# Reordered start of batch 0's projection: chunk pieces, first layer-norm block and first-layer bias sums, with an added ScalarE wait

A Trainium2 kernel in raw Bass, reviewed for correctness before it was run.

## The reference

~~~python
import numpy as np
import jax
import jax.numpy as jnp
def _softmax(x, axis=-1):
    return jax.nn.softmax(x, axis=axis)
def _gelu(x):
    return jax.nn.gelu(x, approximate=True)
def _silu(x):
    return jax.nn.silu(x)
def _sigmoid(x):
    return jax.nn.sigmoid(x)
def _layernorm(x, axis=-1, eps=1e-05):
    m = jnp.mean(x, axis=axis, keepdims=True)
    v = jnp.var(x, axis=axis, keepdims=True)
    return (x - m) / jnp.sqrt(v + eps)
def _scatter_add(tgt, idx, src, axis=0):
    return tgt.at[idx].add(src)
def _segment_sum(src, seg, n):
    return jax.ops.segment_sum(src, seg, n)
kernel_name = 'mk_seq_postln_d1_jaxref_r4_c37fb6'
def setup_inputs(seed: int=0):
    np.random.seed(seed)
    _w = jnp.asarray
    def _L0_attn_setup():
        import jax, jax.numpy as jnp
        import numpy as np
        B, T, D, H, STRIDE, MLP = (2, 512, 256, 16, 8, 1024)
        HD = D // H
        EPS = 1e-05
        def _ln(x, g, b):
            m = x.mean(-1, keepdims=True)
            v = x.var(-1, keepdims=True)
            return (x - m) * jax.lax.rsqrt(v + EPS) * g + b
        key = jax.random.key(seed)
        ks = jax.random.split(key, 6)
        s = lambda k, shape: jax.random.normal(k, shape, jnp.float32) * 0.02
        return {'x': jax.random.normal(ks[0], (B, T, D), jnp.float32), 'w_in': s(ks[1], (3 * D, D)), 'b_in': jnp.zeros((3 * D,), jnp.float32), 'w_out': s(ks[2], (D, D)), 'b_out': jnp.zeros((D,), jnp.float32), 'w1': s(ks[3], (MLP, D)), 'b1': jnp.zeros((MLP,), jnp.float32), 'w2': s(ks[4], (D, MLP)), 'b2': jnp.zeros((D,), jnp.float32), 'ln1_g': jnp.ones((D,), jnp.float32), 'ln1_b': jnp.zeros((D,), jnp.float32), 'ln2_g': jnp.ones((D,), jnp.float32), 'ln2_b': jnp.zeros((D,), jnp.float32)}
    _L0_attn_in = _L0_attn_setup()
    def _L0_ffn_setup():
        import jax, jax.numpy as jnp
        import numpy as np
        B, S, D, F, E, R = (4, 512, 256, 1024, 8, 4)
        key = jax.random.key(seed)
        ks = jax.random.split(key, 8)
        s_in = 1.0 / np.sqrt(D)
        s_ff = 1.0 / np.sqrt(F)
        return {'hidden_states': jax.random.normal(ks[0], (B, S, D), jnp.float32), 'gate_W': jax.random.normal(ks[1], (E, D), jnp.float32) * s_in, 'gate_b': jnp.zeros((E,), jnp.float32), 'wi_W': jax.random.normal(ks[2], (F, D), jnp.float32) * s_in, 'wi_b': jnp.zeros((F,), jnp.float32), 'wo_W': jax.random.normal(ks[3], (D, F), jnp.float32) * s_ff, 'wo_b': jnp.zeros((D,), jnp.float32), 'lora_A': jax.random.normal(ks[4], (E, R, D), jnp.float32) * s_in, 'lora_B': jax.random.normal(ks[5], (E, F, R), jnp.float32) * 0.02}
    _L0_ffn_in = _L0_ffn_setup()
    _d = {'L0_attn_x': _L0_attn_in['x'], 'L0_attn_w_in': _L0_attn_in['w_in'], 'L0_attn_b_in': _L0_attn_in['b_in'], 'L0_attn_w_out': _L0_attn_in['w_out'], 'L0_attn_b_out': _L0_attn_in['b_out'], 'L0_attn_w1': _L0_attn_in['w1'], 'L0_attn_b1': _L0_attn_in['b1'], 'L0_attn_w2': _L0_attn_in['w2'], 'L0_attn_b2': _L0_attn_in['b2'], 'L0_attn_ln1_g': _L0_attn_in['ln1_g'], 'L0_attn_ln1_b': _L0_attn_in['ln1_b'], 'L0_attn_ln2_g': _L0_attn_in['ln2_g'], 'L0_attn_ln2_b': _L0_attn_in['ln2_b'], 'L0_ffn_gate_W': _L0_ffn_in['gate_W'], 'L0_ffn_gate_b': _L0_ffn_in['gate_b'], 'L0_ffn_wi_W': _L0_ffn_in['wi_W'], 'L0_ffn_wi_b': _L0_ffn_in['wi_b'], 'L0_ffn_wo_W': _L0_ffn_in['wo_W'], 'L0_ffn_wo_b': _L0_ffn_in['wo_b'], 'L0_ffn_lora_A': _L0_ffn_in['lora_A'], 'L0_ffn_lora_B': _L0_ffn_in['lora_B']}
    _x0 = _d['L0_attn_x']
    _d['L0_attn_x'] = jax.random.normal(jax.random.fold_in(jax.random.key(seed), 1), (4, 2048, 256), dtype=_x0.dtype)
    del _x0
    return _d
def reference(L0_attn_x, L0_attn_w_in, L0_attn_b_in, L0_attn_w_out, L0_attn_b_out, L0_attn_w1, L0_attn_b1, L0_attn_w2, L0_attn_b2, L0_attn_ln1_g, L0_attn_ln1_b, L0_attn_ln2_g, L0_attn_ln2_b, L0_ffn_gate_W, L0_ffn_gate_b, L0_ffn_wi_W, L0_ffn_wi_b, L0_ffn_wo_W, L0_ffn_wo_b, L0_ffn_lora_A, L0_ffn_lora_B):
    def _L0_attn_ref(x, w_in, b_in, w_out, b_out, w1, b1, w2, b2, ln1_g, ln1_b, ln2_g, ln2_b):
        import jax, jax.numpy as jnp
        import numpy as np
        B, T, D, H, STRIDE, MLP = (2, 512, 256, 16, 8, 1024)
        HD = D // H
        EPS = 1e-05
        def _ln(x, g, b):
            m = x.mean(-1, keepdims=True)
            v = x.var(-1, keepdims=True)
            return (x - m) * jax.lax.rsqrt(v + EPS) * g + b
        Bs, Ts, Ds = x.shape
        xn = _ln(x, ln1_g, ln1_b)
        qkv = xn @ w_in.T + b_in
        q, k, v = jnp.split(qkv, 3, axis=-1)
        to_heads = lambda t: t.reshape(Bs, Ts, H, HD).transpose(0, 2, 1, 3)
        q, k, v = (to_heads(q), to_heads(k), to_heads(v))
        scores = jnp.einsum('bhqd,bhkd->bhqk', q, k) / jnp.sqrt(jnp.float32(HD))
        idx = jnp.arange(Ts)
        allowed = (idx % STRIDE == 0)[:, None] | (idx[:, None] == idx[None, :])
        scores = jnp.where(allowed, scores, -jnp.inf)
        attn = jax.nn.softmax(scores, axis=-1)
        o = jnp.einsum('bhqk,bhkd->bhqd', attn, v)
        o = o.transpose(0, 2, 1, 3).reshape(Bs, Ts, Ds)
        o = o @ w_out.T + b_out
        x = x + o
        xn = _ln(x, ln2_g, ln2_b)
        h = jax.nn.gelu(xn @ w1.T + b1, approximate=False)
        x = x + (h @ w2.T + b2)
        return x
    def _L0_ffn_ref(hidden_states, gate_W, gate_b, wi_W, wi_b, wo_W, wo_b, lora_A, lora_B):
        import jax, jax.numpy as jnp
        import numpy as np
        B, S, D, F, E, R = (4, 512, 256, 1024, 8, 4)
        x = hidden_states
        logits = jnp.einsum('bsd,ed->bse', x, gate_W) + gate_b
        top1 = jnp.argmax(jax.nn.softmax(logits, axis=-1), axis=-1)
        base = jnp.einsum('bsd,fd->bsf', x, wi_W) + wi_b
        out = jnp.zeros_like(x)
        for i in range(lora_A.shape[0]):
            lora = jnp.einsum('bsr,fr->bsf', jnp.einsum('bsd,rd->bsr', x, lora_A[i]), lora_B[i])
            inter = jax.nn.relu(base + lora)
            expert_out = jnp.einsum('bsf,df->bsd', inter, wo_W) + wo_b
            mask = (top1 == i).astype(x.dtype)[..., None]
            out = out + mask * expert_out
        return out
    x = L0_attn_x
    x = _layernorm(x + _L0_attn_ref(x, L0_attn_w_in, L0_attn_b_in, L0_attn_w_out, L0_attn_b_out, L0_attn_w1, L0_attn_b1, L0_attn_w2, L0_attn_b2, L0_attn_ln1_g, L0_attn_ln1_b, L0_attn_ln2_g, L0_attn_ln2_b), axis=-1)
    x = _layernorm(x + _L0_ffn_ref(x, L0_ffn_gate_W, L0_ffn_gate_b, L0_ffn_wi_W, L0_ffn_wi_b, L0_ffn_wo_W, L0_ffn_wo_b, L0_ffn_lora_A, L0_ffn_lora_B), axis=-1)
    return x
_drawn_inputs = setup_inputs
def setup_inputs(seed=0):
    import zlib
    import numpy as np
    out = dict(_drawn_inputs(seed))
    spreads = {'L0_attn_b_in': (0.0, 0.531),
     'L0_attn_b_out': (0.0, 0.1),
     'L0_attn_b1': (0.0, 0.468),
     'L0_attn_b2': (0.0, 0.1),
     'L0_attn_ln1_g': (1.0, 0.6),
     'L0_attn_ln1_b': (0.0, 0.8),
     'L0_attn_ln2_g': (1.0, 0.6),
     'L0_attn_ln2_b': (0.0, 0.8),
     'L0_ffn_gate_b': (0.0, 0.8),
     'L0_ffn_wi_b': (0.0, 0.1),
     'L0_ffn_wo_b': (0.0, 0.1)}
    factors = {'L0_ffn_gate_W': 2.695}
    for name, (base, spread) in spreads.items():
        noise = np.random.default_rng([zlib.crc32(name.encode()), seed]).standard_normal(out[name].shape)
        drawn = base * np.exp(spread * noise) if base else spread * noise
        out[name] = jnp.asarray(drawn.astype(out[name].dtype))
    for name, factor in factors.items():
        out[name] = (out[name] * factor).astype(out[name].dtype)
    return out
~~~

## The kernel before

This version passed the check below.

Parts that the change does not touch are left out, as marked.

~~~python
from contextlib import ExitStack
import concourse.bass as bass
from concourse import mybir
F32 = mybir.dt.float32
F32R = mybir.dt.float32r
ALU = mybir.AluOpType
ACT = mybir.ActivationFunctionType
AX = mybir.AxisListType
P = 128
B, T, D = 4, 2048, 256
H, HD = 16, 16
STRIDE = 8
F = 1024
E, R = 8, 4
EPS = 1e-5
NT = T // P
KT = D // P
LAST = B - 1
FT = F // P
NQ = NT // STRIDE
QW = NQ * P
AT = 2
NA = NT // AT
AW = AT * P
XB = 4
CT = 4
NC = NT // CT
CW = CT * P
PAIRS = H // 2
PR = 2 * HD
VW = HD + 1
HROWS = 3 * HD
SROWS = HROWS + 2
HALF = P // 2
UNITS = 2 * NQ
PIECES = T // 512
MPP = NQ * PIECES
KK = NT // 2
STEPS_B = PAIRS * KK
SLOTS = 3
LEAD = MPP + MPP // 2
EARLY = LEAD
ER = E * R
UROWS = 3 * ER + 2
GW = 2 * (E + ER)
LAG = 2
RING = 3
ROWS = 3
NPICK = 12
FIRST, BIAS_AT, MEND, GROUPS = 6, 10, 14, 25
CHUNKS = [2, 3, 4, 5, 6, 7, 0, 1]
PLACE = {c: q for q, c in enumerate(CHUNKS)}
BLOCKS, PHASE = [], []
# ... lines 54 to 62 left out
BLOCK_OF = {s: k for k, s in enumerate(BLOCKS)}
ITEMS = FT * len(BLOCKS)
ROW_OF = [k % ROWS for k in range(len(BLOCKS) - 1)] + [(len(BLOCKS) - 3) % ROWS]
def blocks_of(what, b):
    return [k for k, s in enumerate(PHASE) if s == (what, b)]
def build_steps():
# ... lines 69 to 87 left out
    def piece(b, q, part):
        c = CHUNKS[q]
        if part == 0:
            if q + 1 < NA:
                put(("pb", b, CHUNKS[q + 1]))
            put(("pk", b, c))
            if q and CHUNKS[q - 1]:
                put(("stx", b, CHUNKS[q - 1]))
            elif q:
                put(("stq", b))
        elif part == 1:
            put(("pv", b, c, 0))
            put(("stk", b, c))
            if q + 2 < NA and (b or q != 2):
                put(("pa", b, CHUNKS[q + 2]))
            if c:
                put(("xc", b, c))
        else:
            if q + 1 < NA:
                put(("pt", b, CHUNKS[q + 1]))
            put(("pv", b, c, 1))
            put(("vx", b, c))
            if c == 0:
                put(("pq", b))
            if q and q + XB - 1 < NA:
                put(("ldx", b, CHUNKS[q + XB - 1]))
    def pieces(b):
        return [(b, q, part) for q in range(NA) for part in range(3)]
    def out_chain(b):
        return [[("ot", b, PAIRS - 1), ("os", b, PAIRS - 1)], [("ott", b)], [("opj", b)], [("stg", b)]]
    def after(k, f, at):
        if k < 0:
            return
        what = BLOCKS[k][0]
        if f == 2:
            put(("la", k))
        if what == "M" and f == at:
            put(("lb", k))
        if what == "F" and f in (3, 4):
            put(("lf", k, f - 3))
        if f == (at + 1 if what == "M" else 5):
            put(("st", k))
    def rows_in(k, f, at):
        if f == (3 if k == 1 else 0) and BLOCKS[k][0] == "M":
            put(("ld", k))
        if f == at and PHASE[k][0] != "tail" and k + 2 < len(BLOCKS) - 1 and BLOCKS[k + 2][0] == "F":
            put(("ld", k + 2))
    mine = [0]
    def mx(b):
        m = mine[0]
        if m < PAIRS * MPP:
            put(("mx", b, m // MPP, m % MPP))
            mine[0] += 1
            if m % MPP == MPP - 1:
                put(("ng", b, m // MPP))
    def projection(b):
        blocks = blocks_of("projection", b)
        todo = pieces(b)
        extra, weights = {}, {}
        if b == 0:
            k = blocks[0]
            now = {0: (5, 6, 7), 1: (8, 9)}
            for j in range(9):
                piece(*todo.pop(0))
                for g in now.get(j, ()):
                    put(("wt", g))
                for s in {5: [("l2a", k), ("bi", 0)], 6: [("l2b", k), ("bi", 1)],
                          8: [("tn", k, 0), ("pa", b, CHUNKS[4]), ("tn", k, 1)]}.get(j, []):
                    put(s)
            weights = {0: (10, 11), 1: (12, 13)}
            for g in range(MEND, GROUPS):
                weights[2 + g - MEND] = (g,)
            share = [3, 2, 3, 2, 3, 2]
            twos = (10, 12, 14, 16, 17, 19)
        else:
            k = blocks[1]
            for j, s in enumerate(out_chain(b - 1)):
                extra.setdefault(j, []).extend(s)
            for j, s in {3: [("l2l", k)], 5: [("l2a", k)], 6: [("l2b", k)]}.items():
                extra.setdefault(j, []).extend(s)
            share = [2] * 7 + [4] + [2] * 4
            twos = (16, 17, 24, 25, 32, 33)
        n = FT * len(blocks)
        ended = None
        for j in range(n):
            i = FT * blocks[0] + j
            k, f = i // FT, i % FT
            ready = k + 1
            usual = BLOCKS[ready][0] if not (b and j < FT) else None
            now = [todo.pop(0) for _ in range(min(share[j] if j < len(share) else 0, len(todo)))]
            put(("up", i, 0))
            put(("up", i, 1))
            pending.append(i)
            if now:
                piece(*now.pop(0))
            for g in weights.get(j, ()):
                put(("wt", g))
            if usual == "F" and f == 7:
                put(("pi", ready))
            down(0)
            if usual == "M" and f == 7:
                put(("tn", ready, 1))
            if j == n - 1:
                put(("sc", b, 0, 0))
                mx(b)
            down(1)
            put(("ev", i))
            if b and j == 7:
                put(("tn", ready, 0))
            if now:
                piece(*now.pop(0))
            if b and j == 7:
                put(("tn", ready, 1))
            while now:
                piece(*now.pop(0))
            for s in extra.get(j, []):
                put(s)
            if usual == "M":
                for s in {0 if j >= FT else 2: [("l2l", ready)], 3: [("l2a", ready)], 4: [("l2b", ready)],
                          6: [("tn", ready, 0)]}.get(f, []):
                    put(s)
            elif usual == "F":
                for s in {2: [("tn", ready, 0)], 3: [("tn", ready, 1), ("xw", ready)], 4: [("ga", ready)],
                          5: [("pick", ready, 0), ("pick", ready, 1)], 6: [("pick", ready, 2), ("pick", ready, 3)]}.get(f, []):
                    put(s)
            after(k - 1, f, 5)
            rows_in(k, f, 7)
            if ended is None and not todo:
                ended = j
            if ended is not None:
                if j == ended + 1:
                    put(("stx", b, CHUNKS[-1]))
                if j in (ended + 2, ended + 4, ended + 10):
                    put(("kld", b, (ended + 2, ended + 4, ended + 10).index(j)))
# ... lines 222 to 228 left out
    def attention(b):
# ... lines 230 to 256 left out
        def moves(s):
# ... lines 258 to 262 left out
            if b + 1 < B:
                if s == 6 * KK + 1:
                    for q in range(XB):
                        put(("ldx", b + 1, CHUNKS[q]))
                for at, one in ((53, ("pa", b + 1, CHUNKS[0])), (55, ("pb", b + 1, CHUNKS[0])), (58, ("pt", b + 1, CHUNKS[0])),
                                (60, ("pa", b + 1, CHUNKS[1]))):
                    if s == at:
                        put(one)
# ... lines 271 to 282 left out
        for quarter in range(4 * n):
# ... lines 284 to 302 left out
            elif part == 2:
                down(0)
                hook = dict(zip(at, ([("tn", ready, 0)], [("tn", ready, 1), ("xw", ready)], [("ga", ready)], [("pi", ready)]))).get(f, [])
                taken = bool(hook)
                if hook and hook[0][0] == "pi" and alone and alone[0][0][0] == "mt":
# ... lines 308 to 323 left out
    def tail(b):
        first, middle, third, last = blocks_of("tail", b)
        def items(k, extra, ended):
            for f in range(FT):
# ... lines 328 to 335 left out
                else:
                    put(("up", i, 1))
                    down(0)
                    if k == first and f == 7:
                        put(("tn", k + 1, 1))
                    down(1)
                put(("ev", i))
                for s in extra.get(f, []):
                    put(s)
                after(ended, f, 4)
        chain = out_chain(b)
        items(first, {0: [("l2l", middle)] + chain[0], 1: chain[1], 2: chain[2], 3: chain[3], 4: [("l2a", middle)],
                      5: [("ld", middle), ("l2b", middle)], 6: [("tn", middle, 0)]}, first - 1)
        items(middle, {0: [("ld", third)], 3: [("tn", third, 0)], 4: [("tn", third, 1), ("xw", third)], 5: [("ga", third)],
                       6: [("pick", third, 0), ("pick", third, 1)], 7: [("pick", third, 2), ("pick", third, 3)]}, first)
        items(third, {1: [("la", middle)], 3: [("lb", middle)], 4: [("tn", last, 0)], 5: [("tn", last, 1), ("xw", last)],
                      6: [("ga", last), ("pick", last, 0), ("pick", last, 1)], 7: [("pick", last, 2), ("pick", last, 3)]}, -1)
        items(last, {}, third)
# ... lines 354 to 359 left out
        for h in range(2):
            put(("fb", h))
    put(("ldx", 0, CHUNKS[0]))
    put(("lw", 0))
    put(("ldx", 0, CHUNKS[1]))
    put(("lw", 1))
    put(("ldx", 0, CHUNKS[2]))
    put(("ldx", 0, CHUNKS[3]))
    put(("lw", 2))
    put(("pa", 0, CHUNKS[0]))
    put(("pb", 0, CHUNKS[0]))
    put(("pt", 0, CHUNKS[0]))
    put(("pa", 0, CHUNKS[1]))
    put(("setup",))
    for b in range(B):
# ... lines 375 to 379 left out
STEPS = build_steps()
COUNT = {}
_kinds = {}
for _s in STEPS:
    _kinds[_s[0]] = _kinds.get(_s[0], 0) + 1
    assert _s not in COUNT, _s
    COUNT[_s] = _kinds[_s[0]]
# ... lines 387 to 391 left out
LN, LN_STEPS = {}, []
for _s in STEPS:
    if _s[0] in ("l2a", "la"):
        LN[_s] = len(LN)
        LN_STEPS.append(_s)
NORMED, FINAL = {}, {}
for _s in STEPS:
    if _s[0] == "l2b" or (_s[0] == "lb" and BLOCKS[_s[1]][0] == "M"):
        NORMED[_s] = CT * (len(NORMED) + 1)
    elif _s[0] == "lf":
        FINAL[_s[1:]] = AT * (len(FINAL) + 1)
IN, MX, OUT, UP, DOWN, KQ = 3, 2, 4, 5, 6, 2
ALONE = ("tn", "ga", "pi", "mt", "ot", "ott", "opj")
def bank_of(k):
    if k < FIRST:
        return (2, 0, 1, 3, 4, 5)[k]
    if k < MEND:
        return OUT + k % 4 if k < BIAS_AT else DOWN + k % 2
    return OUT
BANK, EARLIER = {}, {}
_latest = {}
_beside = False
for _s in STEPS:
# ... lines 415 to 422 left out
    elif _w in ALONE:
        _banks = [UP if _beside else OUT]
    elif _w == "pt":
        _banks = [IN]
    elif _w in ("pk", "pq"):
        _banks = [KQ]
    elif _w == "pv":
        _banks = [_s[3]]
    elif _w == "mx":
# ... lines 432 to 452 left out
for _s in STEPS:
    if _s[0] == "stx":
        if not at_first(*_s[1:]):
            _k = sum(_n) % 2
# ... lines 457 to 460 left out
        XS_STORE[_s[1:]] = (_k, 16 * _m[_k])
    if _s[0] == "ldx":
        _k = PLACE[_s[2]] % XB
        _l[_k] += 1
        XLOAD[_s[1:]] = (_k, 16 * _l[_k])
ROW_STORE, ROW_LOAD, ROW_FREE = {}, {}, {}
# ... lines 467 to 477 left out
KCP, KCP_AT = [0] * SLOTS, {}
# ... lines 479 to 483 left out
KCP = [_n // B for _n in KCP]
COLS, BIN_DONE, CVB = 1, 8, 15
A_SETUP = 25
# ... lines 487 to 492 left out
SG = setup_groups()
assert len(SG) == GROUPS
def casts(k):
    return k + 1 + (2 <= k < 5)
def lows(k):
    if k < FIRST:
        return BIN_DONE + (1, 2, 5, 3, 4, 9)[k]
    return D_FIRST + min(k, GROUPS - 3) - FIRST + 1 + 9 * (k >= BIAS_AT) + 5 * (k >= GROUPS - 3)
D_FIRST = lows(FIRST - 1)
D_SETUP = lows(GROUPS - 1)
def attention_ffn_kernel(nc, x, w_in, b_in, w_out, b_out, w1, b1, w2, b2, ln1_g, ln1_b, ln2_g, ln2_b,
                         gate_W, gate_b, wi_W, wi_b, wo_W, wo_b, lora_A, lora_B, out):
    ctx = ExitStack()
    with ctx:
# ... lines 507 to 518 left out
        def sem(name):
            return ctx.enter_context(nc.semaphore(name))
# ... lines 521 to 572 left out
        SLOT = 9216
# ... lines 574 to 606 left out
        ps = ctx.enter_context(nc.psum_tensor("ps", [P, 8, 512], F32))
        x1_d = nc.dram_tensor("x1_d", [B, P, NQ, STRIDE, D], F32, kind="Internal").ap()
        xs_d = nc.dram_tensor("xs_d", [B, P, NQ, STRIDE, D], F32, kind="Internal").ap()
        y_d = nc.dram_tensor("y_d", [B, P, NQ, STRIDE, D], F32, kind="Internal").ap()
        k_d = nc.dram_tensor("k_d", [H, HROWS, T], F32, kind="Internal").ap()
        q_d = nc.dram_tensor("q_d", [H, HROWS, QW], F32, kind="Internal").ap()
        ones_d = nc.dram_tensor("ones_d", [2, T], F32, kind="Internal").ap()
# ... lines 614 to 666 left out
        def _(sp):
# ... lines 668 to 691 left out
            def step(what, *a):
                b = a[0] if a else None
                if what == "lw":
                    load_weights(b)
                elif what == "ldx":
                    c = a[1]
                    q = PLACE[c]
                    if q >= XB:
                        k, n = XS_STORE[(b, CHUNKS[q - XB])]
                        sp.wait_ge(xsst[k], n)
                    elif b:
                        sp.wait_ge(score_done, N("sc", b - 1, 5, KK - 1))
                    k, n = XLOAD[(b, c)]
                    sp.dma_start(xin[k][:], x_v[b, :, :, c, :]).then_inc(xld[k], 16)
                elif what == "stk":
                    c = a[1]
                    n = N("pk", b, c)
                    sp.wait_ge(kh_done, KT * n)
                    sp.wait_ge(kl_done, KT * n)
# ... lines 711 to 718 left out
                elif what == "stq":
# ... lines 720 to 722 left out
                    for m in range(KT):
                        for blk, part in enumerate((0, 0, 1)):
                            sp.dma_start(q_d[PAIRS * m:PAIRS * (m + 1), HD * blk:HD * (blk + 1), :], qstage[m][:, part, :].bitcast(F32)).then_inc(stq, 16)
                elif what == "stx":
                    c = a[1]
                    if not at_first(b, c):
                        sp.wait_ge(x1_done, N("stx", b, c))
                        k, n = X1_STORE[(b, c)]
                        sp.dma_start(x1_d[b, :, :, c, :], x1o[k][:]).then_inc(x1st[k], 16)
                    sp.wait_ge(xs_done, N("stx", b, c))
                    k, n = XS_STORE[(b, c)]
                    sp.dma_start(xs_d[b, :, :, c, :], xin[k][:]).then_inc(xsst[k], 16)
                elif what == "kld":
                    p = a[1]
                    i = p % SLOTS
                    if p == 0:
                        n = N("pk", b, CHUNKS[-1])
                        for j in range(2):
                            sp.wait_ge(stw[j], 48 * KT * (n // 2))
                        sp.wait_ge(stq, 48 * KT * N("pq", b))
                        sp.wait_ge(vmm_done, N("vx", b, CHUNKS[-1]))
                        if b == 0:
                            sp.wait_ge(onesw, 16)
# ... lines 746 to 775 left out
                elif what == "l2l":
# ... lines 777 to 783 left out
                    m = N("l2l", a[0])
                    sp.wait_ge(turn_done, N("tn", before("l2a", a[0])[1], 1))
                    if m == 1:
                        sp.wait_ge(xs_done, 2)
# ... lines 788 to 833 left out
        def _(pool):
# ... lines 835 to 843 left out
            def step(what, *a):
                b = a[0] if a else None
                if what == "pa":
                    n = N("pa", b, a[1])
                    i = (n - 1) % 2
                    pool.wait_ge(avare_done, n)
                    nc.gpsimd.tensor_tensor(arstd[:, i, :], avare[:, i, :], mhalf[:, 0:AT], ALU.pow).then_inc(arstd_done, 1)
                elif what == "xc":
                    c = a[1]
                    n = N("xc", b, c)
                    x_c = xin[PLACE[c] % XB]
                    if n > 4:
# ... lines 856 to 860 left out
                    if n == 1:
                        pool.wait_ge(d_setup, D_FIRST)
                    x1 = tiles_of(x1in[:])[:, :, c % 2, :] if at_first(b, c) else x1o[(n - 1) % 2][:]
                    nc.gpsimd.tensor_tensor(x1, x_c[:], crow[:, None, :].to_broadcast([P, AT, D]), ALU.add
                                            ).then_inc(xc_done, 1)
                    pool.wait_ge(anorm_done, AT * N("pb", b, c))
                    pool.wait_ge(xc_done, n)
                    if n == 1:
                        pool.wait_ge(wload[11], 16)
                    nc.gpsimd.tensor_tensor(x_c[:], x_c[:], brow[:, None, :].to_broadcast([P, AT, D]), ALU.add).then_inc(xb_done, 1)
                elif what == "vx" and a[1]:
                    c = a[1]
                    n = N("xc", b, c)
                    x_c = xin[PLACE[c] % XB]
                    pool.wait_ge(x1_done, n)
# ... lines 876 to 890 left out
                elif what == "opj":
# ... lines 892 to 895 left out
                    nc.gpsimd.tensor_tensor(xg[:], xg[:], x1, ALU.add).then_inc(xsg_done, 1)
                elif what in ("l2a", "la"):
                    k = LN[(what, a[0])]
                    pool.wait_ge(vare_done, k + 1)
# ... lines 900 to 911 left out
                elif what == "xw":
                    if N("xw", a[0]) == 1:
                        pool.wait_ge(wload[12], 32)
                    pool.wait_ge(turn_done, N("tn", a[0], 1))
                    y = rows[ROW_OF[a[0]]]
                    nc.gpsimd.tensor_tensor(y[:], y[:], wob[:, None, :].to_broadcast([P, CT, D]), ALU.add).then_inc(xw_done, 1)
# ... lines 918 to 924 left out
        def _(act):
            def group(k):
# ... lines 927 to 934 left out
                    elif what == "qk":
                        act.wait_ge(d_setup, COLS)
                        nc.scalar.activation(wa[0][:, i, 0:512], bank, ACT.Copy, scale=cols[:, G1 + i:G1 + i + 1]
                                             ).then_inc(a_setup, 1)
# ... lines 939 to 956 left out
            def setup():
                for k in range(FIRST - 1):
                    group(k)
                act.wait_ge(d_setup, BIN_DONE)
            def step(what, *a):
                b = a[0] if a else None
                if what == "setup":
                    setup()
                elif what == "wt":
                    group(b)
                elif what == "pt":
                    n = N("pt", b, a[1])
                    act.wait_ge(ta_done, n)
                    if PLACE[a[1]] >= 2:
# ... lines 971 to 973 left out
                    nc.scalar.activation(xt[(n - 1) % 2][0][:].rearrange("p k n -> p (k n)"), ps[:, IN, :],
                                         ACT.Copy).then_inc(tah_done, 1)
                elif what == "pk":
                    n = N("pk", b, a[1])
                    i = (n - 1) % 2
                    act.wait_ge(kmm_done, n)
# ... lines 980 to 983 left out
                    for m in range(KT):
                        nc.scalar.activation(kst[i][:, m, :], ps[:, KQ, AW * m:AW * (m + 1)],
                                             ACT.Identity, bias=cols[:, BIN + KT + m:BIN + KT + m + 1]).then_inc(kh_done, 1)
                elif what == "vx":
                    c = a[1]
                    act.wait_ge(vmm_done, N("vx", b, c))
                    if b and PLACE[c] == 0:
                        act.wait_ge(av_done, N("at", b - 1, PAIRS - 1, KK - 1))
# ... lines 992 to 1013 left out
                    act.wait_ge(oturn_done, n)
                    if n > 1:
                        act.wait_ge(otok_done, NQ * (n - 1))
                    nc.scalar.activation(osum[:], ps[:, BANK[(what, *a)], 0:NQ * P].rearrange(
                        "p (t i e v) -> p t i e v", t=NQ, i=2, e=2)[:, :, :, :, 0:VW], ACT.Copy).then_inc(otc_done, 1)
                elif what == "sc":
                    n = N("sc", *a)
                    act.wait_ge(score_done, n)
                    if a[1:] == (0, 0):
                        act.wait_ge(turn_done, N("tn", BLOCK_OF[("M", b, 3)], 1))
                    elif a[1:] == (0, 1):
                        if b:
                            act.wait_ge(oproj_done, b)
                    else:
                        act.wait_ge(av_done, n - 2)
                    nc.scalar.activation(prob[(n - 1) % 2][:].rearrange("p e i q -> p (e i q)"),
                                         ps[:, 0:2, :].rearrange("p a n -> p (a n)"), ACT.Exp).then_inc(exp_done, 1)
                elif what == "tn":
                    k, part = a
                    act.wait_ge(turn_done, N("tn", k, part))
                    if k >= 2 and part == 0:
                        act.wait_ge(up_done, FT * (k - 1))
                    nc.scalar.activation(turned[k % 2][0][:, part, :], ps[:, BANK[(what, *a)], :], ACT.Copy).then_inc(turnh_done, 1)
                elif what == "ott":
                    act.wait_ge(ott_done, N("ott", b))
                    if b:
                        act.wait_ge(oproj_done, b)
                    act.wait_ge(av_done, N("at", b, PAIRS - 1, KK - 1))
                    nc.scalar.activation(ot[0][:].rearrange("p k q -> p (k q)"), ps[:, BANK[(what, *a)], :], ACT.Copy).then_inc(oth_done, 1)
                elif what == "ga":
                    n = N("ga", a[0])
                    act.wait_ge(gate_done, n)
                    if n > 1:
                        act.wait_ge(pick_done, NPICK * (n - 1))
                    nc.scalar.activation(gcopy[:], ps[:, BANK[(what, *a)], 0:CT * GW].rearrange("p (t g) -> p t g", t=CT), ACT.Copy
                                         ).then_inc(gatec_done, 1)
                elif what == "pi":
                    n = N("pi", a[0])
                    act.wait_ge(pickt_done, n)
                    if n > 1:
                        act.wait_ge(up_done, FT * (before("pi", a[0])[1] + 1))
                    nc.scalar.activation(ust[:], ps[0:UROWS, BANK[(what, *a)], :], ACT.Copy).then_inc(ust_done, 1)
                elif what == "up" and a[1] == 1:
                    i = a[0]
                    act.wait_ge(up_done, i + 1)
                    if i >= 2:
                        act.wait_ge(lo_done, i - 1)
                    if BLOCKS[i // FT][0] == "M":
                        f = i % FT
                        nc.scalar.activation(gel[i % 2][:], ps[:, UP, :], ACT.Gelu, bias=cols[:, B1C + f:B1C + f + 1]).then_inc(act_done, 1)
                    else:
                        nc.scalar.activation(gel[i % 2][:], ps[:, UP, :], ACT.Relu).then_inc(act_done, 1)
                elif what == "ev":
                    i = a[0]
                    act.wait_ge(act_done, i + 1)
                    if i >= RING:
                        act.wait_ge(down_done, i - RING + 1)
                    nc.scalar.activation(hid[i % RING][0][:], gel[i % 2][:], ACT.Copy).then_inc(hi_done, 1)
            for s in STEPS:
                step(*s)
        @block.vector
        def _(dve):
            chain = [0]
            def link(ins, hold=True):
                chain[0] += 1
                ins.then_inc(d_setup, 1)
                if hold:
                    dve.wait_ge(d_setup, chain[0])
            def setup():
                dve.wait_ge(p_ident, 2)
                dve.wait_ge(vturn, 1)
                link(nc.vector.tensor_copy(cols[:, 0:18], ps[:, 7, 0:18]))
                assert chain[0] == COLS
                dve.wait_ge(wload[0], 16)
                dve.wait_ge(wload[2], 32)
                for m in range(6):
                    link(nc.vector.tensor_tensor_reduce(out=junk[:], in0=nwin[:, m, :], in1=lnb[:, 0, :], scale=1.0, scalar=0.0,
                                                        op0=ALU.mult, op1=ALU.add, accum_out=cols[:, BINS + m:BINS + m + 1]))
                link(nc.vector.tensor_tensor(cols[:, BIN:BIN + 6], cols[:, BIN:BIN + 6], cols[:, BINS:BINS + 6], ALU.add))
                assert chain[0] == BIN_DONE
                for k in (0, 1, 3, 4, 2):
                    group(k)
                dve.wait_ge(p_const, 2 + E)
                for k in range(KT):
                    link(nc.vector.tensor_scalar(cvb[:, k, :], vals[:, 0:P], cols[:, BIN + 4 + k:BIN + 5 + k], None, ALU.mult))
                assert chain[0] == CVB
                link(nc.vector.tensor_scalar(cols[:, QB:QB + KT], cols[:, BIN:BIN + KT], float(HD) ** -0.5, None, ALU.mult))
            def biases(half):
                if half == 0:
                    dve.wait_ge(wload[4], 16)
                    dve.wait_ge(wload[10], 16)
# ... lines 1105 to 1119 left out
            def group(k):
# ... lines 1121 to 1148 left out
                elif what == "ga":
# ... lines 1150 to 1152 left out
                    lora()
                assert chain[0] == lows(k), (k, chain[0], lows(k))
            def ln_a(k, y):
                j = k % 2
# ... lines 1157 to 1159 left out
                if k >= 2:
# ... lines 1161 to 1163 left out
                    else:
                        dve.wait_ge(norm_done, NORMED[("l2b" if what == "l2a" else "lb", blk)])
                for i in range(CT):
                    nc.vector.bn_aggr(mv[:, j, i, :], stats[:, j, i, :]).then_inc(aggr_done, 1)
# ... lines 1168 to 1209 left out
            def step(what, *a):
# ... lines 1211 to 1213 left out
                elif what == "wt":
                    group(b)
                elif what == "bi":
                    biases(b)
                elif what == "pa":
                    c = a[1]
                    n = N("pa", b, c)
                    i = (n - 1) % 2
                    k, v = XLOAD[(b, c)]
# ... lines 1223 to 1229 left out
                    nc.vector.tensor_scalar(avare[:, i, :], amv[:, i, :, 1], EPS, None, ALU.add).then_inc(avare_done, 1)
                elif what == "pb":
                    c = a[1]
                    n = N("pb", b, c)
                    i = (n - 1) % 2
                    dve.wait_ge(arstd_done, n)
                    if n > 1:
                        dve.wait_ge(ta_done, n - 1)
                    for t in range(AT):
                        nc.vector.tensor_scalar(xn[t][:], xin[PLACE[c] % XB][:, t, :], amv[:, i, t, 0:1], arstd[:, i, t:t + 1],
                                                ALU.subtract, ALU.mult).then_inc(anorm_done, 1)
                elif what == "pt":
                    n = N("pt", b, a[1])
                    t = xt[(n - 1) % 2]
                    dve.wait_ge(tah_done, n)
                    nc.vector.tensor_tensor(t[1][:].rearrange("p k n -> p (k n)"), ps[:, IN, :],
                                            t[0][:].rearrange("p k n -> p (k n)"), ALU.subtract).then_inc(tal_done, 1)
                elif what == "pk":
                    n = N("pk", b, a[1])
                    i = (n - 1) % 2
                    for m in range(KT):
                        dve.wait_ge(kh_done, KT * n)
                        nc.vector.scalar_tensor_tensor(
                            out=kst[i][:, KT + m, :], in0=ps[:, KQ, AW * m:AW * (m + 1)],
                            scalar=cols[:, BIN + KT + m:BIN + KT + m + 1], in1=kst[i][:, m, :],
                            op0=ALU.add, op1=ALU.subtract).then_inc(kl_done, 1)
                elif what == "vx" and a[1]:
                    c = a[1]
                    n = N("xc", b, c)
                    x1 = tiles_of(x1in[:])[:, :, c % 2, :] if at_first(b, c) else x1o[(n - 1) % 2][:]
                    dve.wait_ge(xc_done, n)
                    dve.wait_ge(vcp_done, N("vx", b, c))
                    nc.vector.tensor_tensor(x1, x1, ps[:, 0:2, D:2 * D], ALU.add).then_inc(x1_done, 1)
                elif what == "pq":
# ... lines 1264 to 1322 left out
                elif what == "opj":
# ... lines 1324 to 1326 left out
                    nc.vector.tensor_tensor(x1, x1g[:], ps[:, BANK[(what, *a)], :].rearrange("p (t d) -> p t d", t=NQ), ALU.add
                                            ).then_inc(x1g_done, 1)
                elif what == "l2a":
                    if a[0]:
                        dve.wait_ge(x1ld, 16 * N("l2l", *a))
                    else:
                        dve.wait_ge(x1_done, 2)
                    if PHASE[a[0]][0] == "tail":
                        dve.wait_ge(x1g_done, N("opj", LAST))
                    ln_a(LN[("l2a", *a)], x1in)
                elif what == "l2b":
                    if a[0] == 0:
                        dve.wait_ge(xs_done, 2)
                    if PHASE[a[0]][0] == "tail":
                        dve.wait_ge(xsg_done, N("opj", LAST))
                    ln_b(LN[("l2a", *a)], x1in)
                elif what == "tn":
                    k, part = a
                    dve.wait_ge(turnh_done, N("tn", k, part))
                    nc.vector.tensor_tensor(turned[k % 2][1][:, part, :], ps[:, BANK[(what, *a)], :], turned[k % 2][0][:, part, :],
                                            ALU.subtract).then_inc(turnl_done, 1)
# ... lines 1348 to 1393 left out
        def _(pe):
# ... lines 1395 to 1399 left out
            def group(k):
# ... lines 1401 to 1421 left out
                    elif what == "crow":
                        pe.wait_ge(d_setup, CVB)
                        for m in range(KT):
                            last = mm(o[:, 0:D], cvb[:, m, :], wof[:, m, :], start=m == 0, stop=m == 1)
# ... lines 1426 to 1441 left out
                    elif what == "bst":
                        pe.wait_ge(d_setup, lows(GROUPS - 3))
                        for m in range(4):
                            last = turn(P * m, lbs[:, 4 * i + m, :], n=UROWS)
# ... lines 1446 to 1452 left out
            def bank_free(*s):
                for what, *a in EARLIER.get(s, []):
                    if what == "wt":
                        pe.wait_ge(a_setup, casts(a[0]))
                        pe.wait_ge(d_setup, lows(a[0]))
                    elif what == "pt":
                        pe.wait_ge(tal_done, N(what, *a))
                    elif what == "pk":
                        pe.wait_ge(kl_done, KT * N(what, *a))
                    elif what == "pq":
                        pe.wait_ge(qf_done, KT * N(what, *a))
                    elif what == "pv":
                        pe.wait_ge(vcp_done, N("vx", a[0], a[1]))
                        if a[1]:
                            pe.wait_ge(x1_done, N("xc", a[0], a[1]))
                    elif what == "mx":
                        pe.wait_ge(maxr_done, N(what, *a))
# ... lines 1470 to 1475 left out
                    elif what == "dn":
                        pe.wait_ge(sum_done, 2 * (a[0] // FT) + a[1] + 1)
                    elif what == "tn":
                        pe.wait_ge(turnl_done, N(what, *a))
                    elif what == "mt":
# ... lines 1481 to 1491 left out
            def step(what, *a):
# ... lines 1493 to 1497 left out
                if what == "wt":
                    if FIRST <= b < BIAS_AT and bank_of(b) < FIRST:
                        pe.wait_ge(d_setup, lows(bank_of(b)))
                    group(b)
                    return
# ... lines 1503 to 1510 left out
                elif what == "pk":
                    n = N("pk", b, a[1])
                    t = xt[(n - 1) % 2]
                    if n == 1:
                        pe.wait_ge(a_setup, casts(1))
                        pe.wait_ge(d_setup, lows(1))
                    pe.wait_ge(tal_done, n)
                    for m in range(KT):
# ... lines 1519 to 1522 left out
                elif what == "pv":
                    c, i = a[1:]
                    t = xt[(N("pk", b, c) - 1) % 2]
                    if N("pv", b, c, i) == 1:
                        pe.wait_ge(a_setup, casts(4))
                        pe.wait_ge(d_setup, lows(2))
                    n = 2 * D if c else D
                    for k in range(KT):
# ... lines 1531 to 1596 left out
                elif what == "tn":
                    k, part = a
                    if BLOCKS[k][0] == "M":
                        y = x1in
                        pe.wait_ge(norm_done, NORMED[("l2b", k)])
                    elif k in ROW_LOAD:
                        i, v = ROW_LOAD[k]
# ... lines 1604 to 1611 left out
                elif what == "ga":
                    k = a[0]
                    if N("ga", k) == 1:
                        pe.wait_ge(a_setup, A_SETUP)
                        pe.wait_ge(d_setup, D_SETUP)
                    pe.wait_ge(turnl_done, N("tn", k, 1))
                    t = turned[k % 2]
                    for i in range(CT):
# ... lines 1620 to 1629 left out
                elif what == "up":
# ... lines 1631 to 1633 left out
                    if a == (0, 0):
                        pe.wait_ge(a_setup, casts(BIAS_AT - 1))
                        pe.wait_ge(d_setup, lows(BIAS_AT - 1))
                    if f == 0:
                        pe.wait_ge(turnl_done, N("tn", blk, k))
                    last = three(ps[:, UP, :], [t[:, k, P * f:P * f + P] for t in wup[w]], [t[:, k, :] for t in turned[blk % 2]],
                                 k == 0, w == "M" and k == KT - 1)
# ... lines 1641 to 1657 left out
_INS = ["L0_attn_x", "L0_attn_w_in", "L0_attn_b_in", "L0_attn_w_out", "L0_attn_b_out", "L0_attn_w1", "L0_attn_b1",
# ... lines 1659 to 1661 left out
def kernel(**inputs):
# ... lines 1663 to 1667 left out
    for name in _INS:
        a = _np.ascontiguousarray(inputs[name])
        arrays[f"in_{name}"] = a
        args.append(nc.dram_tensor(f"in_{name}", a.shape, mybir.dt.from_np(a.dtype), kind="ExternalInput").ap())
    args.append(nc.dram_tensor("out_0", (B, T, D), F32, kind="ExternalOutput").ap())
# ... lines 1673 to 1676 left out
~~~

## The change

The change gets the first MLP block of batch 0 to its up-projection sooner. The last four of the nine opening projection pieces are written out by hand, so that the layer norm of block 0 and its two `tn` turns are no longer held up by the `b1` bias sums on VectorE. Those sums (`bi` 0 and 1) now run after the turns, while TensorE starts on `up`. ScalarE waits for them explicitly before its first Gelu, and `pa` of chunk 6 follows them.

~~~diff
--- before.py
+++ after.py
@@ -146,15 +146,19 @@
         extra, weights = {}, {}
         if b == 0:
             k = blocks[0]
             now = {0: (5, 6, 7), 1: (8, 9)}
-            for j in range(9):
+            for j in range(5):
                 piece(*todo.pop(0))
                 for g in now.get(j, ()):
                     put(("wt", g))
-                for s in {5: [("l2a", k), ("bi", 0)], 6: [("l2b", k), ("bi", 1)],
-                          8: [("tn", k, 0), ("pa", b, CHUNKS[4]), ("tn", k, 1)]}.get(j, []):
-                    put(s)
+            del todo[:4]
+            c, d = CHUNKS[1], CHUNKS[2]
+            for s in (("pt", b, d), ("pb", b, CHUNKS[3]), ("pv", b, c, 1), ("vx", b, c), ("ldx", b, CHUNKS[4]), ("l2a", k),
+                      ("pk", b, d), ("stx", b, c), ("pv", b, d, 0), ("stk", b, d), ("pt", b, CHUNKS[3]), ("xc", b, d),
+                      ("l2b", k), ("pv", b, d, 1), ("vx", b, d), ("ldx", b, CHUNKS[5]), ("tn", k, 0), ("tn", k, 1),
+                      ("bi", 0), ("bi", 1), ("pa", b, CHUNKS[4])):
+                put(s)
             weights = {0: (10, 11), 1: (12, 13)}
             for g in range(MEND, GROUPS):
                 weights[2 + g - MEND] = (g,)
             share = [3, 2, 3, 2, 3, 2]
@@ -1055,8 +1059,10 @@
                     nc.scalar.activation(ust[:], ps[0:UROWS, BANK[(what, *a)], :], ACT.Copy).then_inc(ust_done, 1)
                 elif what == "up" and a[1] == 1:
                     i = a[0]
                     act.wait_ge(up_done, i + 1)
+                    if i == 0:
+                        act.wait_ge(d_setup, lows(BIAS_AT - 1) + 9)
                     if i >= 2:
                         act.wait_ge(lo_done, i - 1)
                     if BLOCKS[i // FT][0] == "M":
                         f = i % FT
~~~

## The check

The check is the build for the chip, then a run in the instruction-level simulator with its race detector on. The run must end, and the outputs must be finite and agree with the reference within bounds. The ways it can end:

A. it passes
B. a data race: two accesses to the same memory (SBUF, PSUM or DRAM) that nothing orders, a PSUM bank conflict among them
C. a semaphore race: a wait that different increments can meet, or an increment or clear that is not ordered with a wait and can change what the wait sees
D. deadlock or hang: instructions wait on each other for ever, whether the build finds the cycle, the simulator stops, or the run times out
E. NaN or inf turns up in an output or on the way
F. wrong values: finite, but they differ from the reference by more than the check allows
G. a read of memory that was never written or still holds another tile's data, or an access out of bounds
H. the build refuses the kernel: no space, an operand or instruction that the hardware rules do not allow, or a check of the builder such as low-precision accumulation
I. the chip stops the program with an error

## The review, before the run

**Step set.** `pieces(0)` 5 to 8 are (1,2), (2,0), (2,1) and (2,2), and `del todo[:4]` drops exactly those after five have been emitted. With `c, d = 3, 4`, expanding `piece` by hand gives:
- pt 4, pv(3,1), vx 3, ldx 6
- pb 5, pk 4, stx 3
- pv(4,0), stk 4, xc 4
- pt 5, pv(4,1), vx 4, ldx 7

Adding l2a, l2b, bi 0/1, tn 0/1 and pa 6 gives the new tuple. Nothing is missing or doubled, so `assert _s not in COUNT` holds. The order within each kind is unchanged, so every `N(...)`, `LN`, `NORMED`, `XLOAD` and `XS_STORE` value stays the same.

**Which engine streams change.**
- TensorE: pt4, pv31, pk4, pv40, pt5, pv41, tn0, tn1, as before. The `EARLIER` bank waits are therefore the same.
- ScalarE: pt4, vx3, pk4, pt5, vx4, tn0, tn1, as before, plus the new wait.
- GpSimd: vx3, l2a, xc4, vx4, pa6, as before.
- SP: ldx6, stx3, stk4, ldx7, as before.
- VectorE is the only stream reordered: pt4, pb5, vx3, l2a, pk4, pt5, l2b, vx4, tn0, tn1, bi0, bi1, pa6.

**Deadlock on VectorE.**
- pb 5 waits `arstd_done` 4, from pa 5, which is already issued. It also waits `ta_done` 3, from PE pt 4, which needs only pb 4 and pt 3.
- pt 5 now precedes l2b. It waits `tah_done` 4, hence PE pt 5 behind pk 4 and pv(4,0). Those need `tal_done` 3, `kl_done` of chunk 3, `vcp_done` 2 and `x1_done` 2, all produced earlier. None needs l2b.
- l2b needs `xs_done` 2 and GpSimd's l2a, which follow from vx 3 and l2a.
- vx 4 needs `xc_done` 3 and ScalarE vx 4, behind pt 5. Neither waits on l2b.
- tn 0 needs `norm_done` 4 from l2b. tn 1 reuses the bank after `turnl_done` 1.

No cycle appears.

**Bias columns.** Gelu reads `cols[:, B1C + f...]`. Formerly the order came through bi, `turnl_done` and `up_done`. That path is gone, and `act.wait_ge(d_setup, lows(BIAS_AT - 1) + 9)` replaces it.
- `lows(9)` is D_FIRST+4 and `lows(10)` is D_FIRST+14.
- Group 10 adds one link, so the biases end at D_FIRST+13, which is the awaited value.
- Groups 5 to 9 precede bi and group 10 follows it, so `assert chain[0] == lows(k)` still holds.
- VectorE alone raises `d_setup`, so no other increment can meet the wait. VectorE needs nothing from Gelu 0 to reach that value.
- Later Gelus follow in ScalarE order.

**Double buffers.**
- `xn` is rewritten by pb 5 only after `ta_done` 3.
- `amv`/`arstd` slot 0 is reused by pa 6, still after pb 4.
- `xt[1]` is reused by pt 5 through ScalarE's unchanged wait.
- `x1in` is normalised in place only after GpSimd has read it (`xs_done` 2).

**Least trusted place.** The bias sums read staged `w1` and a layer-norm row and write a scratch output, and they now run after `tn` has written `turned[0]`. If a hidden layout overlays staged `w1` or the scratch on `turned[0]`, the sums or the low halves would be wrong.

The old order limits this only in part. ScalarE's tn 0 was already unordered with bi 1 there, because it needed only l2b. An overlay on `gel` or `hid` is covered by the new wait. GpSimd work after pa 6, and SP work after stk 5, still follow bi. Between stk 4 and stk 5 the visible SP steps only reload `xin` or store. No visible line suggests an overlay on `turned[0]`.

**Numerics.** Operations, dtypes and accumulation order are unchanged.

Chances: A 0.76, B 0.08, C 0.01, D 0.03, E 0.01, F 0.08, G 0.02, H 0.01, I 0.00.

Forecast: A

## The result

The version passed the check. It also gave the right result on a Trainium2 chip.

## An earlier try

An earlier version of this change failed with a data race:

~~~text
RaceCondition: Single-core race (core 0)
WRITE(gel0_105) without proper synchronization with prior op WRITE(junk_150) which is DVE instruction #90, but this WRITE is only synchronized with DVE instructions through #83.
Prior Instruction I-5628 : DVE TENSOR_TENSOR_REDUCE wait:S[d_setup]>=24 out=[dt.float32@junk_150_set:[[256, 128], [1, 256]], dt.float32@cols_69_set+27:[[64, 128], [1, 1]]] in=[dt.float32@nw1_142_set+768:[[2048, 128], [1, 256]], dt.float32@lnb_143_set+256:[[512, 128], [1, 256]], 0, 1] isa_opcode=174 verify=True op_name=TENSOR_TENSOR_REDUCE rd1_en=True subdim=0 shape=CustomDveShape.TTSS imm2=0.0 row=1 perf_max=0 stateful=False 
Current Instruction I-2403 : ACT Activation wait:S[up_done]>=1 out=[dt.float32@gel0_105_set:[[512, 128], [1, 512]]] in=[dt.float32@ps_set+2560:[[4096, 128], [1, 512]], dt.float32@cols_69_set+10:[[64, 128], [1, 1]], 1, 0] func=ActivationFunctionType.Gelu  update:S[act_done]++1
Current Instruction Traceback:
  File 
~~~

From that version to this one:

~~~diff
--- before.py
+++ after.py
@@ -1054,18 +1054,20 @@
                 elif what == "pi":
                     n = N("pi", a[0])
                     act.wait_ge(pickt_done, n)
                     if n > 1:
                         act.wait_ge(up_done, FT * (before("pi", a[0])[1] + 1))
                     nc.scalar.activation(ust[:], ps[0:UROWS, BANK[(what, *a)], :], ACT.Copy).then_inc(ust_done, 1)
                 elif what == "up" and a[1] == 1:
                     i = a[0]
                     act.wait_ge(up_done, i + 1)
+                    if i == 0:
+                        act.wait_ge(d_setup, lows(BIAS_AT - 1) + 9)
                     if i >= 2:
                         act.wait_ge(lo_done, i - 1)
                     if BLOCKS[i // FT][0] == "M":
                         f = i % FT
                         nc.scalar.activation(gel[i % 2][:], ps[:, UP, :], ACT.Gelu, bias=cols[:, B1C + f:B1C + f + 1]).then_inc(act_done, 1)
                     else:
                         nc.scalar.activation(gel[i % 2][:], ps[:, UP, :], ACT.Relu).then_inc(act_done, 1)
                 elif what == "ev":
                     i = a[0]
~~~

## Which parts matter

Each of these was run through the same check:

- the change without its part at lines 150 to 150 (from `for j in range(9):`) of the kernel before: was refused by the build ("AssertionError: ('pt', 0, 4) /   line 389, in <module>: assert _s not in COUNT, _s")
- the change without its part at lines 154 to 156 (from `for s in {5: [("l2a", k), ("bi", 0)], 6: [("l2b", k), ("bi", 1)],`) of the kernel before: was refused by the build ("AssertionError: [1] /   line 380, in <module>: STEPS = build_steps() /   line 376, in build_steps: projection(b)")
- the change without its part at lines 1059 to 1059 (from `if i >= 2:`) of the kernel before: failed with a data race ("RaceCondition: Single-core race (core 0) / WRITE(gel0_105) without proper synchronization with prior op WRITE(junk_150) which is DVE instruction #90, but this WRITE is only synchronized with DVE instructions through #83. / Prior Instruction I-5628 : DVE TENSOR_TENSOR_REDUCE wait:S[d_setup]>=24 out=[dt.float32@junk_150_set:[[256, 128], [1, 256]], dt.float32@cols_69_set+27:[[64, 128], [1, 1]]] in=[dt.float32@nw1_142_set+768:[[2048, 128], [1, 256]], dt.float32@lnb_143_set+256:[[512, 128], [1, 256]], 0, 1] isa_opcode=174 verify=True op_name=TENSOR_TENSOR_RED")

## Why

**Where the order used to come from.** ScalarE's first Gelu waits `act.wait_ge(up_done, i + 1)`. TensorE's `up` waits `pe.wait_ge(turnl_done, N("tn", blk, k))`, which VectorE raises in `tn`. In the kernel before, `bi` 0 and 1 stood before both `tn` steps in VectorE's stream. A Gelu that had seen `up_done` was therefore also behind the bias sums. The change puts the sums after the turns, so that chain now covers VectorE only through `tn` and says nothing about `bi`.

**What the lost order guarded.** The earlier try and the run without the added wait fail with the same race. The Gelu's `WRITE(gel0_105)` is not ordered with `WRITE(junk_150)`, a TENSOR_TENSOR_REDUCE that also writes `cols` and reads `nw1`. Two differently named tensors are reported on one write pair, so they share bytes; the lines that place them are left out. The Gelu also reads `cols` from offset 10 as its bias. That read needs the finished sums too, though the report names only the write pair.

**Why the added wait closes it.** The counts can be worked out from the printed code.
- `lows(5)` is 8 + 9 = 17, so `D_FIRST` is 17.
- `lows(9)` is 17 + 9 - 6 + 1 = 21.
- `lows(10)` is 17 + 10 - 6 + 1 + 9 = 31.
- Group 10 takes the last of these, so the biases own counts 22 to 30, and `lows(BIAS_AT - 1) + 9` is 30.

The racing instruction carries a wait for 24 and so raises the semaphore to 25, inside that range. Only VectorE's `link` is shown raising `d_setup`. At 30 every bias link has completed. The guard `if i == 0` is enough because later Gelus follow the first in ScalarE's own stream.

**What a small slip would do.** Waiting for a count below 25 would leave the reported write uncovered. Waiting for 29 would let the Gelu go before the last bias link (not run). Waiting for 31 would hang (not run).
- In code order, ScalarE's `up` (0, 1) precedes its `pk` of chunk 5, and VectorE's `pk` of chunk 5 precedes `wt` 10.
- ScalarE at `up` (0, 1) would wait for VectorE's link in `wt` 10.
- VectorE could not get there, because its `pk` waits `dve.wait_ge(kh_done, KT * n)`, which is raised by ScalarE's `pk`, behind the waiting Gelu.

The value 30 avoids this: `bi` stands before that `pk` in VectorE's stream.

**The hand-written step list.** It must carry exactly the steps of the pieces it replaces, plus the layer norm, turns, sums and `pa` of chunk 6. With the old `range(9)` kept, the build refuses `('pt', 0, 4)` at `assert _s not in COUNT, _s`. With both the new tuple and `del todo[:4]` left out (the old lines kept after `range(5)`), the build refuses inside `projection` with `AssertionError: [1]`; the line that asserts is not shown. Order within each kind is unchanged, so the counts in `N`, `LN` and `XLOAD` stay the same.

**VectorE's new order.** `pt` 5 now precedes `l2b`, as `pk` 4 already did, and `pb` 5 now precedes `vx` 3. By the review's trace, none of the waits behind `pb` 5 or `pt` 5 leads to a VectorE step that now stands after it. The passing run bears this out.

**What is not settled.** The runs do not show whether the stale bias read would also have been reported, or whether values would have been wrong without the wait. They do not show which buffers share memory with the staged weights, or which others with the scratch, beyond the fact that the detector found no further conflict in the passing version.

## On a chip

The version gave the right result on a Trainium2 chip, but that is not evidence for each ordering under every timing (nothing shown goes further). One thing for a chip run to confirm is back-to-back VectorE dependences: the Trainium skill's page "VectorE: DVE Perf Modes" says the pipeline drain does not make a same-engine read-after-write safe, and the reorder gives some VectorE instructions new neighbours.

## The review in hindsight

The forecast was right. The deciding step was the bias-column paragraph. It saw that the path through `turnl_done` and `up_done` no longer covers `bi`, computed that the biases end at D_FIRST+13, and matched that to the awaited value. The run without the wait confirms that the version fails without this line.

The review gave the bias read as the reason for the wait. The reported conflict is the write pair on `gel0` and `junk`. It did cover that case with "An overlay on `gel` or `hid` is covered by the new wait", which is exactly the overlay the tool found.

The place it trusted least, an overlay on `turned[0]`, produced no report in the passing run. The allocation lines that would have closed it by reading are left out, so the remaining doubt was fair.

## What to carry to other kernels

When work on one engine is moved later to unblock another, list every consumer that was ordered behind it only through the step it used to precede; each now needs its order from somewhere else, such as a direct wait. Look at scratch outputs as well as results: here the reported conflict was a junk output sharing bytes with a later activation buffer. Check the awaited count from both sides, since too low leaves a race and too high can name an increment that sits behind the waiter itself.
